# A change to a kernel

A Trainium2 kernel in Tile for eight cores. Each change is traced through the code before it is run; then its result is given, and at the end why.

## The inputs

From the reference program:

~~~python
kernel_name = 'mk_sandwich_d1_jaxref_r8_2f93e9'
_drawn_inputs = setup_float32
def setup_float32(seed: int=0):
    np.random.seed(seed)
    _w = jnp.asarray
    def _L0_attn_setup():
        import math
        import jax, jax.numpy as jnp
        import numpy as np
        N_HEAD = 16
        key = jax.random.key(0)
        k1, k2, k3, k4 = jax.random.split(key, 4)
        B, T, C, R = (4, 256, 128, 64)
        std = 0.02
        return {'hidden_states': jax.random.normal(k1, (B, T, C), dtype=jnp.float32), 'W_basis': jax.random.normal(k2, (R, C), dtype=jnp.float32) * std, 'W_v': jax.random.normal(k3, (C, C), dtype=jnp.float32) * std, 'b_v': jnp.zeros((C,), dtype=jnp.float32), 'W_o': jax.random.normal(k4, (C, C), dtype=jnp.float32) * std, 'b_o': jnp.zeros((C,), dtype=jnp.float32)}
    _L0_attn_in = _L0_attn_setup()
    def _L0_ffn_setup():
        import jax, jax.numpy as jnp
        import numpy as np
        D_IN, D_HID = (128, 512)
        def _ternary(key, shape):
            return jax.random.randint(key, shape, -1, 2).astype(jnp.float32)
        def _tlin(x, w, s):
            return jnp.einsum('bsi,oi->bso', x, w) * s
        key = jax.random.key(0)
        ks = jax.random.split(key, 12)
        inv = lambda fan: 1.0 / np.sqrt(fan).astype(np.float32)
        return {'x': jax.random.normal(ks[0], (4, 256, D_IN), dtype=jnp.float32), 'w1_w': _ternary(ks[1], (D_HID, D_IN)), 'w1_s': jax.random.uniform(ks[2], (D_HID,), dtype=jnp.float32) * inv(D_IN), 'w2_w': _ternary(ks[3], (D_HID, D_IN)), 'w2_s': jax.random.uniform(ks[4], (D_HID,), dtype=jnp.float32) * inv(D_IN), 'h1_w': _ternary(ks[5], (D_HID, D_HID)), 'h1_s': jax.random.uniform(ks[6], (D_HID,), dtype=jnp.float32) * inv(D_HID), 'h2_w': _ternary(ks[7], (D_HID, D_HID)), 'h2_s': jax.random.uniform(ks[8], (D_HID,), dtype=jnp.float32) * inv(D_HID), 'w3_w': _ternary(ks[9], (D_IN, D_HID)), 'w3_s': jax.random.uniform(ks[10], (D_IN,), dtype=jnp.float32) * inv(D_HID)}
    _L0_ffn_in = _L0_ffn_setup()
    _d = {'L0_attn_hidden_states': _L0_attn_in['hidden_states'], 'L0_attn_W_basis': _L0_attn_in['W_basis'], 'L0_attn_W_v': _L0_attn_in['W_v'], 'L0_attn_b_v': _L0_attn_in['b_v'], 'L0_attn_W_o': _L0_attn_in['W_o'], 'L0_attn_b_o': _L0_attn_in['b_o'], 'L0_ffn_w1_w': _L0_ffn_in['w1_w'], 'L0_ffn_w1_s': _L0_ffn_in['w1_s'], 'L0_ffn_w2_w': _L0_ffn_in['w2_w'], 'L0_ffn_w2_s': _L0_ffn_in['w2_s'], 'L0_ffn_h1_w': _L0_ffn_in['h1_w'], 'L0_ffn_h1_s': _L0_ffn_in['h1_s'], 'L0_ffn_h2_w': _L0_ffn_in['h2_w'], 'L0_ffn_h2_s': _L0_ffn_in['h2_s'], 'L0_ffn_w3_w': _L0_ffn_in['w3_w'], 'L0_ffn_w3_s': _L0_ffn_in['w3_s']}
    _x0 = _d['L0_attn_hidden_states']
    _d['L0_attn_hidden_states'] = jax.random.normal(jax.random.fold_in(jax.random.key(0), 1), (8, 1024, 128), dtype=_x0.dtype)
    del _x0
    return _d
def setup_float32(seed=0):
    import zlib
    import numpy as np
    out = dict(_drawn_inputs(seed))
    spreads = {'L0_attn_b_v': (0.0, 0.1), 'L0_attn_b_o': (0.0, 0.1)}
    factors = {}
    for name, (base, spread) in spreads.items():
        noise = np.random.default_rng([zlib.crc32(name.encode()), seed]).standard_normal(out[name].shape)
        drawn = base * np.exp(spread * noise) if base else spread * noise
        out[name] = jnp.asarray(drawn.astype(out[name].dtype))
    for name, factor in factors.items():
        out[name] = (out[name] * factor).astype(out[name].dtype)
    return out
def setup_inputs():
    return {k: jnp.asarray(v).astype(jnp.bfloat16) for k, v in setup_float32(0).items()}
~~~

## The kernel

This version passes the check below.

~~~python
import math
from contextlib import ExitStack
import concourse.bass as bass
import concourse.tile as tile
from concourse import mybir
from concourse.libnrt import PhysicalAddress, get_dma_mask_from_physical, logical_to_physical_core_id
BF = mybir.dt.bfloat16
F32 = mybir.dt.float32
I32 = mybir.dt.int32
ACT = mybir.ActivationFunctionType
ALU = mybir.AluOpType
AX = mybir.AxisListType
ENG = mybir.EngineType
EPS = 1e-5
NEG = -1e30
BASIS_SAFE = 4.0
PIECES = [(0, 4), (4, 6), (6, 7), (7, 8)]
def input_shard_spec():
    rank = ("core_a", "core_b", "hbm")
    spec = {"L0_attn_hidden_states": (rank, None, None)}
    for nm in ("h1", "h2"):
        spec[f"L0_ffn_{nm}_w"] = (rank[1:], rank[0])
        spec[f"L0_ffn_{nm}_s"] = (rank[1:],)
    for nm in ("w1", "w2"):
        spec[f"L0_ffn_{nm}_w"] = (rank[1:], None)
        spec[f"L0_ffn_{nm}_s"] = (rank[1:],)
    return spec
def kernel(tc, ins, outs):
    nc = tc.nc
    x = ins["L0_attn_hidden_states"]
    out = outs[0]
    w = {k[3:]: v for k, v in ins.items()}
    with ExitStack() as es:
        const = es.enter_context(tc.tile_pool(name="const", bufs=1))
        work = es.enter_context(tc.tile_pool(name="work", bufs=4))
        small = es.enter_context(tc.tile_pool(name="small", bufs=8))
        psp = es.enter_context(tc.tile_pool(name="psp", bufs=8, space=bass.MemoryType.PSUM))
        dram = es.enter_context(tc.tile_pool(name="dram", bufs=1, space=bass.MemoryType.DRAM))
        es.enter_context(tc.manual_schedule(engines={ENG.PE, ENG.Activation, ENG.DVE, ENG.Pool, ENG.SP}))
        act, dve = nc.scalar.copy, nc.vector.tensor_copy
        def bank(nm, shape, dt=F32):
            return psp.tile(shape, dt, name=nm, tag="ps")
        x_sb = const.tile([128, 8, 128], BF, name="x_sb")
        xv = x[0].rearrange("(t p) c -> p t c", p=128)
        wb = const.tile([64, 128], BF, name="wb")
        wo = const.tile([128, 128], BF, name="wo")
        wv = const.tile([128, 128], BF, name="wv")
        hn = const.tile([128, 2, 256], BF, name="hn")
        wn = const.tile([128, 2, 128], BF, name="wn")
        w3n = const.tile([128, 512], BF, name="w3n")
        scl = const.tile([128, 4], BF, name="scl")
        vec = {}
        def load_vec(nm):
            vb = const.tile([128, 1], BF, name="vb_" + nm)
            nc.sync.dma_start(out=vb[:], in_=w[nm][:].rearrange("(p t) -> p t", t=1))
            vec[nm] = vb
        nc.scalar.preload_act_table_set("natural_log_exp_and_others")
        nc.sync.dma_start(out=x_sb[:, 0:2, :], in_=xv[:, 0:2, :])
        nc.sync.dma_start(out=x_sb[:, 2:4, :], in_=xv[:, 2:4, :])
        nc.sync.dma_start(out=wb[:], in_=w["attn_W_basis"][:, :])
        nc.sync.dma_start(out=wv[:], in_=w["attn_W_v"][:, :])
        nc.sync.dma_start(out=wo[:], in_=w["attn_W_o"][:, :])
        nc.sync.dma_start(out=x_sb[:, 4:8, :], in_=xv[:, 4:8, :])
        for i, nm in enumerate(("ffn_h1", "ffn_h2", "ffn_w1", "ffn_w2")):
            nc.sync.dma_start(out=scl[:, i:i + 1], in_=w[nm + "_s"][:].rearrange("(p t) -> p t", t=1))
        load_vec("attn_b_v")
        load_vec("attn_b_o")
        for i, nm in enumerate(("ffn_h1", "ffn_h2", "ffn_w1", "ffn_w2")):
            nc.sync.dma_start(out=hn[:, i, :] if i < 2 else wn[:, i - 2, :], in_=w[nm + "_w"][:, :])
        load_vec("ffn_w3_s")
        nc.sync.dma_start(out=w3n[:], in_=w["ffn_w3_w"][:, :])
        mine = const.tile([128, 640], BF, name="mine")
        wall = const.tile([128, 8, 640], BF, name="wall")
        half = nc.scalar.partition_id() // 4
        recvs = [dram.tile([8, (b - a) * 128, 128], BF, name=f"recv{a}") for a, b in PIECES]
        cc = es.enter_context(tc.collective(replica_groups=[list(range(8))], shared_outs=[wall[:]] + [r[:] for r in recvs], sems=1 + len(PIECES)))
        warm = const.tile([128, 512], BF, name="warm")
        nc.vector.memset(warm[:], 0.0)
        ones = const.tile([128, 128], BF, name="ones")
        nc.vector.memset(ones[:], 1.0)
        neg = const.tile([128, 128], BF, name="neg")
        nc.vector.memset(neg[:], -1.0 / 128)
        epst = const.tile([128, 1], F32, name="epst")
        nc.vector.memset(epst[:], EPS)
        mhalf = const.tile([128, 2], F32, name="mhalf")
        nc.vector.memset(mhalf[:], -0.5)
        onef = const.tile([128, 1], F32, name="onef")
        nc.vector.memset(onef[:], 1.0)
        ident = const.tile([128, 128], BF, name="ident")
        nc.gpsimd.affine_select(out=ident[:], in_=ones[:], pattern=[[-1, 128]], compare_op=ALU.is_equal,
                                fill=0.0, base=0, channel_multiplier=1)
        cent = const.tile([128, 128], BF, name="cent")
        nc.gpsimd.affine_select(out=cent[:], in_=neg[:], pattern=[[-1, 128]], compare_op=ALU.not_equal,
                                fill=1.0 - 1.0 / 128, base=0, channel_multiplier=1)
        va = const.tile([128, 8, 130], BF, name="va")
        nc.gpsimd.memset(va[:, :, 128:129], 1.0)
        wps = bank("warmps", [128, 512])
        def keep_warm(n, cols=512):
            for _ in range(n):
                nc.tensor.matmul(wps[:, 0:cols], lhsT=warm[:, 0:128], rhs=warm[:, 0:cols], start=True, stop=True)
        keep_warm(6)
        xT = const.tile([128, 1024], BF, name="xT")
        LT = const.tile([64, 1024], BF, name="LT")
        mv0 = const.tile([128, 8, 2], F32, name="mv0")
        rs0 = const.tile([128, 8], F32, name="rs0")
        lvw = const.tile([128, 192], BF, name="lvw")
        dg = const.tile([128, 8, 128], BF, name="dg")
        def x_stats(t0, t1):
            sts = []
            for t in range(t0, t1):
                st = small.tile([128, 6], F32, name="st0")
                nc.vector.bn_stats(out=st[:], in_=x_sb[:, t, :])
                sts.append(st)
            for t in range(t0, t1):
                nc.vector.bn_aggr(out=mv0[:, t, :], in_=sts[t - t0][:])
        def x_rstd(t0, t1):
            d = rs0[:, t0:t1]
            nc.scalar.activation(out=d, in_=mv0[:, t0:t1, 1], func=ACT.Ln, bias=epst[:])
            nc.scalar.activation(out=d, in_=d, func=ACT.Exp, scale=-0.5)
        def x_diag(t0, t1):
            for t in range(t0, t1):
                nc.vector.tensor_scalar(out=dg[:, t, :], in0=ident[:], scalar1=rs0[:, t:t + 1], scalar2=None, op0=ALU.mult)
        def x_cols(t0, t1):
            ps = bank("xps", [128, 512])
            n = (t1 - t0) * 128
            for u, t in enumerate(range(t0, t1)):
                nc.tensor.matmul(ps[:, u * 128:(u + 1) * 128], lhsT=x_sb[:, t, :], rhs=dg[:, t, :], start=True, stop=True)
            (dve if t0 == 4 else act)(xT[:, t0 * 128:t1 * 128], ps[:, 0:n])
        def latent(t0, t1):
            ps = bank("lps", [64, 512])
            n = (t1 - t0) * 128
            nc.tensor.matmul(ps[:, 0:n], lhsT=lvw[:, 0:64], rhs=xT[:, t0 * 128:t1 * 128], start=True, stop=True)
            nc.scalar.copy(LT[:, t0 * 128:t1 * 128], ps[:, 0:n])
        vps = [None, None]
        def values_bias(c):
            vps[c] = bank("vps", [128, 4, 128])
            for b, m in (("attn_b_v", woT), ("attn_b_o", cent)):
                nc.tensor.matmul(vps[c][:], lhsT=vec[b][:].to_broadcast([128, 128]), rhs=m[:].unsqueeze(1).to_broadcast([128, 4, 128]),
                                 start=b == "attn_b_v", stop=False)
        def values_mm(c):
            for u in range(4):
                t = c * 4 + u
                nc.tensor.matmul(vps[c][:, u, :], lhsT=xT[:, t * 128:(t + 1) * 128], rhs=lvw[:, 64:192], start=False, stop=u == 3)
        aps = bank("aps", [128, 512])
        wbps = bank("wbps", [128, 512])
        woT = const.tile([128, 128], BF, name="woT")
        wbT = const.tile([128, 64], BF, name="wbT")
        junk = const.tile([128, 128], BF, name="junk")
        nm = const.tile([128, 1], F32, name="negm")
        wvc = const.tile([128, 128], BF, name="wvc")
        gram = const.tile([64, 1], F32, name="gram")
        okm = const.tile([1, 1], I32, name="okm")
        def basis_gram():
            nc.tensor.matmul(wbps[0:64, 128:192], lhsT=lvw[:, 0:64], rhs=lvw[:, 0:64], start=True, stop=True)
            nc.scalar.activation(out=junk[0:64, 0:64], in_=wbps[0:64, 128:192], func=ACT.Square, accum_out=gram[:])
        def check_basis():
            nc.tensor.matmul(wbps[0:1, 192:193], lhsT=gram[:], rhs=onef[0:64, :], start=True, stop=True)
            nc.vector.tensor_scalar(out=okm[:], in0=wbps[0:1, 192:193], scalar1=BASIS_SAFE, scalar2=None, op0=ALU.is_le)
        xr = const.tile([128, 8, 128], BF, name="xr")
        xc = const.tile([128, 8, 128], BF, name="xc")
        xrc = const.tile([128, 8, 128], BF, name="xrc")
        xh = const.tile([128, 8, 128], BF, name="xh")
        dsc = const.tile([128, 4, 128], BF, name="dsc")
        def mu_of(c):
            return mv0[:, c * 4:c * 4 + 4, 0].unsqueeze(2).to_broadcast([128, 4, 128])
        def centred_rows(c):
            q = slice(c * 4, c * 4 + 4)
            nc.gpsimd.tensor_tensor(out=xc[:, q, :], in0=x_sb[:, q, :], in1=mu_of(c), op=ALU.subtract)
        def scale_diag():
            nc.gpsimd.tensor_tensor(out=dsc[:], in0=ident[:].unsqueeze(1).to_broadcast([128, 4, 128]),
                                    in1=scl[:].unsqueeze(2).to_broadcast([128, 4, 128]), op=ALU.mult)
        x_stats(0, 2)
        x_rstd(0, 2)
        nc.tensor.matmul(wbps[:, 0:64], lhsT=wb[:], rhs=ident[0:64, 0:64], start=True, stop=True)
        x_stats(2, 4)
        centred_rows(0)
        nc.scalar.activation(out=junk[:], in_=wv[:], func=ACT.Copy, scale=-1.0 / 128, accum_out=nm[:])
        nc.vector.tensor_copy(wbT[:], wbps[:, 0:64])
        x_rstd(2, 4)
        x_diag(0, 2)
        keep_warm(1, 256)
        nc.tensor.matmul(wbps[:, 64:128], lhsT=cent[:], rhs=wbT[:], start=True, stop=True)
        x_cols(0, 2)
        nc.vector.tensor_copy(lvw[:, 0:64], wbps[:, 64:128])
        x_diag(2, 4)
        nc.scalar.activation(out=wvc[:], in_=wv[:], func=ACT.Identity, bias=nm[:])
        nc.tensor.matmul(aps[:, 0:128], lhsT=wo[:], rhs=cent[:], start=True, stop=True)
        keep_warm(1, 384)
        latent(0, 2)
        x_cols(2, 4)
        x_stats(4, 8)
        nc.scalar.copy(woT[:], aps[:, 0:128])
        keep_warm(1, 384)
        x_rstd(4, 8)
        x_diag(4, 8)
        latent(2, 4)
        basis_gram()
        scale_diag()
        nc.tensor.matmul(aps[:, 128:256], lhsT=wvc[:], rhs=woT[:], start=True, stop=True)
        nc.scalar.copy(lvw[:, 64:192], aps[:, 128:256])
        def values(c):
            q = slice(c * 4, c * 4 + 4)
            nc.vector.tensor_copy(va[:, q, 0:128], vps[c][:])
        dw3 = const.tile([128, 128], BF, name="dw3")
        w3T = const.tile([128, 4, 128], BF, name="w3T")
        def share_weights():
            ps = bank("wt", [128, 512])
            for i in range(2):
                for k in range(2):
                    nc.tensor.matmul(ps[:, (i * 2 + k) * 128:(i * 2 + k + 1) * 128], lhsT=hn[:, i, k * 128:(k + 1) * 128], rhs=dsc[:, i, :],
                                     start=True, stop=True)
            pw = bank("wtw", [128, 256])
            for i in range(2):
                nc.tensor.matmul(pw[:, i * 128:(i + 1) * 128], lhsT=wn[:, i, :], rhs=dsc[:, 2 + i, :], start=True, stop=True)
            nc.scalar.copy(mine[:, 0:512], ps[:])
            nc.scalar.copy(mine[:, 512:640], pw[:, bass.ds(half * 128, 128)])
            cc.remote_dma_broadcast_einops(wall[:], mine[:], remote_sem=cc.sems[0], repeat="R p f -> S p R f")
            cc.wait_inc(cc.sems[0], 16, acquire=[wall[:]])
        def hcols(layer, k, o):
            a = layer * 256 + (k % 2) * 128
            return wall[:, (k // 2) * 4 + o, a:a + 128]
        H1, H2 = 0, 1
        def prep_w3(e):
            ps = bank("w3p", [128, 4, 128])
            for i in range(4):
                nc.tensor.matmul(ps[:, i, :], lhsT=w3n[:, i * 128:(i + 1) * 128], rhs=dw3[:], start=True, stop=True)
            e(w3T[:], ps[:])
        pT = const.tile([128, 36 * 128], BF, name="pT")
        GROUPS = [[(0, 0, 1), (1, 0, 2)], [(2, 0, 3)], [(3, 0, 4)], [(4, 0, 4)], [(5, 0, 4)], [(4, 4, 5), (5, 4, 6)],
                  [(6, 0, 4)], [(7, 0, 4)], [(6, 4, 7)], [(7, 4, 8)]]
        pos = {}
        for grp in GROUPS:
            for j, i0, i1 in grp:
                for i in range(i0, i1):
                    pos[j, i] = len(pos) * 128
        def pblk(j, i, n=1):
            return pT[:, pos[j, i]:pos[j, i] + n * 128]
        xT2 = const.tile([128, 1024], BF, name="xT2")
        sall = const.tile([128, 8], F32, name="sall")
        hh = [const.tile([128, 4, 512], BF, name=f"hh{c}") for c in range(2)]
        ys = [None] * 4
        def lcol(t0, t1):
            return LT[:, t0 * 128:t1 * 128]
        def scores(gi):
            sk = bank("sk", [128, 512])
            n = 0
            for j, i0, i1 in GROUPS[gi]:
                for i in range(i0, i1):
                    nc.tensor.matmul(sk[:, n:n + 128], lhsT=lcol(i, i + 1), rhs=lcol(j, j + 1), start=True, stop=True)
                    n += 128
            j, i0, _ = GROUPS[gi][0]
            nc.scalar.activation(out=pblk(j, i0, n // 128), in_=sk[:, 0:n], func=ACT.Exp, scale=0.125)
        def masks(gi):
            for j, i0, i1 in GROUPS[gi]:
                if i1 == j + 1:
                    nc.gpsimd.affine_select(out=pblk(j, j), in_=pblk(j, j), pattern=[[1, 128]], compare_op=ALU.is_ge, fill=0.0, base=0,
                                            channel_multiplier=-1)
        def safe_scores(j, mq, mk):
            m2 = small.tile([128, 2], F32, name="m2")
            nb = (j + 4) // 4
            for b in range(nb):
                i0, i1 = b * 4, min(j + 1, b * 4 + 4)
                sq = bank("sq", [128, 512])
                n = (i1 - i0) * 128
                nc.tensor.matmul(sq[:, 0:n], lhsT=lcol(j, j + 1), rhs=lcol(i0, i1), start=True, stop=i1 <= j)
                if i1 == j + 1:
                    nc.tensor.matmul(sq[:, n - 128:n], lhsT=ident[:], rhs=mq[:], start=False, stop=True)
                nc.vector.tensor_reduce(out=m2[:, b:b + 1], in_=sq[:, 0:n], axis=AX.X, op=ALU.max, negate=True)
            if nb == 2:
                nc.vector.tensor_tensor(out=m2[:, 0:1], in0=m2[:, 0:1], in1=m2[:, 1:2], op=ALU.min)
            dm = work.tile([128, 128], BF, name="dm")
            nc.vector.tensor_scalar(out=dm[:], in0=ident[:], scalar1=m2[:, 0:1], scalar2=None, op0=ALU.mult)
            for b in range(nb):
                i0, i1 = b * 4, min(j + 1, b * 4 + 4)
                sk = bank("sks", [128, 512])
                n = (i1 - i0) * 128
                for i in range(i0, i1):
                    sl = sk[:, (i - i0) * 128:(i - i0 + 1) * 128]
                    nc.tensor.matmul(sl, lhsT=lcol(i, i + 1), rhs=lcol(j, j + 1), start=True, stop=False)
                    nc.tensor.matmul(sl, lhsT=ones[:], rhs=dm[:], start=False, stop=i != j)
                    if i == j:
                        nc.tensor.matmul(sl, lhsT=ident[:], rhs=mk[:], start=False, stop=True)
                nc.scalar.activation(out=pblk(j, i0, i1 - i0), in_=sk[:, 0:n], func=ACT.Exp, scale=0.125)
        def attend(pr):
            if ys[pr] is None:
                ys[pr] = bank("y", [128, 2, 129])
            for u in range(2):
                j = pr * 2 + u
                for i in range(j + 1):
                    nc.tensor.matmul(ys[pr][:, u, :], lhsT=pblk(j, i), rhs=va[:, i, 0:129], start=i == 0, stop=i == j)
        def sums(pr):
            nc.vector.tensor_copy(sall[:, pr * 2:pr * 2 + 2], ys[pr][:, :, 128])
        rsl = [const.tile([128, 2], F32, name=f"rs1{p}") for p in range(4)]
        rsm = [const.tile([128, 2], F32, name=f"rs2{p}") for p in range(4)]
        def pool_rstd(dst, var, eng=None):
            if eng:
                ve = small.tile([128, 2], F32, name="ve")[:, 0:var.shape[-1]]
                eng.tensor_scalar(out=ve, in0=var, scalar1=EPS, scalar2=None, op0=ALU.add)
                var = ve
            nc.gpsimd.tensor_tensor(out=dst, in0=var, in1=mhalf[:, 0:var.shape[-1]], op=ALU.pow)
        def mean_square(dst, src):
            sq = work.tile([128, 128], BF, name="sq")
            nc.scalar.activation(out=sq[:], in_=src, func=ACT.Square, scale=1.0 / math.sqrt(128.0), accum_out=dst)
        def norm1(pr):
            mv = small.tile([128, 2, 2], F32, name="mv1")
            s = sall[:, pr * 2:pr * 2 + 2]
            s2 = small.tile([128, 2], F32, name="s2")
            sts = []
            for u in range(2):
                st = small.tile([128, 6], F32, name="st1")
                nc.vector.bn_stats(out=st[:], in_=ys[pr][:, u, 0:128])
                sts.append(st)
            nc.vector.scalar_tensor_tensor(out=s2[:], in0=s, scalar=EPS, in1=s, op0=ALU.mult, op1=ALU.mult)
            for u in range(2):
                nc.vector.bn_aggr(out=mv[:, u, :], in_=sts[u][:])
            nc.vector.tensor_tensor(out=s2[:], in0=s2[:], in1=mv[:, :, 1], op=ALU.add)
            pool_rstd(rsl[pr][:], s2[:])
        def norm2(pr, by_act):
            var = small.tile([128, 2, 2], F32, name="mv2")
            for u in range(2):
                t = pr * 2 + u
                nc.vector.scalar_tensor_tensor(out=xrc[:, t, :], in0=ys[pr][:, u, 0:128], scalar=rsl[pr][:, u:u + 1], in1=xc[:, t, :],
                                               op0=ALU.mult, op1=ALU.add)
                if by_act:
                    mean_square(var[:, u, 1:2], xrc[:, t, :])
            if not by_act:
                sts = []
                for u in range(2):
                    st = small.tile([128, 6], F32, name="st2")
                    nc.vector.bn_stats(out=st[:], in_=xrc[:, pr * 2 + u, :])
                    sts.append(st)
                for u in range(2):
                    nc.vector.bn_aggr(out=var[:, u, :], in_=sts[u][:])
            pool_rstd(rsm[pr][:], var[:, :, 1], nc.gpsimd if by_act else nc.vector)
        def normed_rows(pr, eng):
            for u in range(2):
                t = pr * 2 + u
                if eng == "dve":
                    nc.vector.tensor_scalar(out=xh[:, t, :], in0=xrc[:, t, :], scalar1=rsm[pr][:, u:u + 1], scalar2=None, op0=ALU.mult)
                else:
                    nc.gpsimd.tensor_tensor(out=xh[:, t, :], in0=xrc[:, t, :], in1=rsm[pr][:, u:u + 1].to_broadcast([128, 128]), op=ALU.mult)
        def normed_cols(pr, eng):
            tp = bank("tp", [128, 256], BF)
            for u in range(2):
                nc.tensor.transpose(tp[:, u * 128:(u + 1) * 128], xh[:, pr * 2 + u, :], ident[:])
            eng(xT2[:, pr * 256:(pr + 1) * 256], tp[:])
        def residual_rows(c):
            q = slice(c * 4, c * 4 + 4)
            nc.gpsimd.tensor_tensor(out=xr[:, q, :], in0=xrc[:, q, :], in1=mu_of(c), op=ALU.add)
        def glu(c):
            cols = slice(c * 512, (c + 1) * 512)
            for o in range(4):
                p1 = bank("p1", [128, 512])
                nc.tensor.matmul(p1[:], lhsT=wall[:, o, 512:640], rhs=xT2[:, cols], start=True, stop=True)
                g = work.tile([128, 512], BF, name="g")
                nc.scalar.activation(out=g[:], in_=p1[:], func=ACT.Silu)
                p2 = bank("p2", [128, 512])
                nc.tensor.matmul(p2[:], lhsT=wall[:, 4 + o, 512:640], rhs=xT2[:, cols], start=True, stop=True)
                nc.vector.tensor_tensor(out=hh[c][:, o, :], in0=p2[:], in1=g[:], op=ALU.mult)
        scores(0)
        masks(0)
        scores(1)
        masks(1)
        scores(2)
        masks(2)
        x_cols(4, 8)
        values_bias(0)
        values_mm(0)
        values(0)
        latent(4, 8)
        check_basis()
        values_bias(1)
        values_mm(1)
        attend(0)
        sums(0)
        norm1(0)
        keep_warm(1, 256)
        attend(1)
        sums(1)
        norm1(1)
        share_weights()
        scores(3)
        norm2(0, False)
        scores(4)
        scores(5)
        masks(5)
        values(1)
        scores(6)
        flag = nc.values_load(okm[0:1, 0:1], engines=[ENG.PE, ENG.Activation, ENG.DVE, ENG.Pool, ENG.SP], min_val=0, max_val=1)
        scores(7)
        norm2(1, False)
        scores(8)
        masks(8)
        scores(9)
        masks(9)
        attend(2)
        normed_rows(0, "dve")
        attend(3)
        with tc.If(flag == 0):
            mq = const.tile([128, 128], BF, name="mq")
            nc.gpsimd.memset(mq[:], 0.0)
            mk = const.tile([128, 128], BF, name="mk")
            nc.gpsimd.affine_select(out=mk[:], in_=mq[:], pattern=[[1, 128]], compare_op=ALU.is_ge,
                                    fill=NEG, base=0, channel_multiplier=-1)
            nc.gpsimd.affine_select(out=mq[:], in_=mq[:], pattern=[[-1, 128]], compare_op=ALU.is_ge,
                                    fill=NEG, base=0, channel_multiplier=1)
            for pr in range(4):
                for u in range(2):
                    safe_scores(pr * 2 + u, mq, mk)
                attend(pr)
            for pr in range(2):
                sums(pr)
                norm1(pr)
                norm2(pr, False)
            normed_rows(0, "dve")
        nc.scalar.preload_act_table_set("silu_and_others")
        normed_cols(0, dve)
        normed_rows(1, "dve")
        normed_cols(1, dve)
        sums(2)
        sums(3)
        centred_rows(1)
        nc.gpsimd.tensor_tensor(out=dw3[:], in0=cent[:], in1=vec["ffn_w3_s"][:].to_broadcast([128, 128]), op=ALU.mult)
        norm1(2)
        norm1(3)
        residual_rows(0)
        o_sb = const.tile([128, 8, 128], BF, name="o_sb")
        a1 = [const.tile([128, 4, 512], BF, name=f"a1{c}") for c in range(2)]
        a2 = [const.tile([128, 4, 512], BF, name=f"a2{c}") for c in range(2)]
        def hidden_mm(src, wT, o, c0, n):
            p = bank("p", [128, 512])
            for k in range(4):
                nc.tensor.matmul(p[:, 0:n], lhsT=hcols(wT, k, o), rhs=src[:, k, c0:c0 + n], start=k == 0, stop=k == 3)
            return p
        def hidden_act(p, dst, o, c0, n):
            nc.scalar.activation(out=dst[:, o, c0:c0 + n], in_=p[:, 0:n], func=ACT.Gelu)
        def hidden(src, wT, dst, c0, n):
            for o in range(4):
                hidden_act(hidden_mm(src, wT, o, c0, n), dst, o, c0, n)
        xr2 = const.tile([128, 6, 128], BF, name="xr2")
        def regroup(t0, t1):
            rows = dram.tile([(t1 - t0) * 128, 128], BF, name=f"rows{t0}")
            nc.sync.dma_start(out=rows[:, :].rearrange("(t p) c -> p t c", p=128), in_=xr[:, t0:t1, :])
            nc.sync.dma_start(out=xr2[:, t0:t1, :], in_=rows[:, :].rearrange("(p u) c -> p u c", p=128))
        def project(t0, t1, piece):
            z = bank("z", [128, 2, 128])
            p0, p1 = piece
            n = p1 - p0
            c = p0 // 4
            a = (p0 % 4) * 128
            for i, t in enumerate(range(t0, t1)):
                for k in range(4):
                    nc.tensor.matmul(z[:, i, :], lhsT=a2[c][:, k, a:a + n * 128][:, t - p0::n], rhs=w3T[:, k, :], start=k == 0, stop=k == 3)
            return z, t0, t1, small.tile([128, 2], F32, name="rs3")
        def stats3(*zs):
            for z, t0, t1, rs in zs:
                n = t1 - t0
                mv = small.tile([128, 2, 2], F32, name="mv3")
                sts = []
                for i in range(n):
                    st = small.tile([128, 6], F32, name="st3")
                    nc.vector.bn_stats(out=st[:], in_=z[:, i, :])
                    sts.append(st)
                for i in range(n):
                    nc.vector.bn_aggr(out=mv[:, i, :], in_=sts[i][:])
                pool_rstd(rs[:, 0:n], mv[:, 0:n, 1], nc.vector)
        def rows3(zr):
            z, t0, t1, rs = zr
            for i, t in enumerate(range(t0, t1)):
                nc.vector.scalar_tensor_tensor(out=o_sb[:, t, :], in0=z[:, i, :], scalar=rs[:, i:i + 1], in1=(xr2 if t < 6 else xr)[:, t, :], op0=ALU.mult, op1=ALU.add)
        def masks_to_root():
            tot = 0
            root = logical_to_physical_core_id(0, 0)
            for r in range(1, 8):
                tot += bin(get_dma_mask_from_physical(logical_to_physical_core_id(r, 0), root)).count("1")
            return tot
        arrivals = masks_to_root()
        def send(pi):
            t0, t1 = PIECES[pi]
            recv = recvs[pi]
            ptc = lambda a: a.rearrange("(p u) c -> p u c", p=128)
            for arm in tc.SwitchCoreId([ENG.Pool, ENG.SP], n=128):
                rank = arm.logical % 8
                if rank:
                    phys = logical_to_physical_core_id(arm.logical - rank, 0)
                    pa = PhysicalAddress.from_phys(phys)
                    cc.remote_dma(ptc(recv[rank]), o_sb[:, t0:t1, :], remote_sem=cc.sems[1 + pi], pid=pa.pnc, routing_id=pa.rid,
                                  dma_engine_mask=get_dma_mask_from_physical(arm.pa.phys, phys))
                else:
                    nc.sync.dma_start(out=ptc(out[0][t0 * 128:t1 * 128, :]), in_=o_sb[:, t0:t1, :])
                    if pi == 0:
                        cc.wait_entry_barrier(synchronizes=[r[:] for r in recvs])
                    cc.wait_inc(cc.sems[1 + pi], arrivals, acquire=[recv[:]])
                    blocks = lambda a: a.rearrange("r (b q) c -> r b (q c)", q=16)
                    nc.sync.dma_start(out=blocks(out[1:8, t0 * 128:t1 * 128, :]), in_=blocks(recv[1:8, :, :]))
        regroup(0, 4)
        glu(0)
        norm2(2, True)
        norm2(3, True)
        normed_rows(2, "dve")
        normed_rows(3, "dve")
        prep_w3(act)
        hidden(hh[0], H1, a1[0], 0, 512)
        normed_cols(2, dve)
        normed_cols(3, dve)
        glu(1)
        residual_rows(1)
        hidden(a1[0], H2, a2[0], 0, 512)
        regroup(4, 6)
        hidden(hh[1], H1, a1[1], 0, 256)
        zs = project(0, 2, (0, 4)), project(2, 4, (0, 4))
        stats3(*zs)
        hidden(a1[1], H2, a2[1], 0, 256)
        rows3(zs[0])
        rows3(zs[1])
        send(0)
        hidden(hh[1], H1, a1[1], 256, 256)
        z4 = project(4, 6, (4, 6))
        stats3(z4)
        hidden(a1[1], H2, a2[1], 256, 128)
        rows3(z4)
        send(1)
        hidden(a1[1], H2, a2[1], 384, 128)
        z6 = project(6, 7, (6, 7))
        stats3(z6)
        z7 = project(7, 8, (7, 8))
        stats3(z7)
        rows3(z6)
        send(2)
        rows3(z7)
        send(3)
~~~

## The check

Each version is built for the chip and then run in the instruction-level simulator with its race detector on. The run must end, and the outputs must be finite and agree with the reference within bounds. A version can fail by a data race, a semaphore race, a deadlock, NaN or inf, wrong values, a read of memory that it has not written, or a refusal by the build. The simulator fills memory that was never written with NaN and refuses most reads of bytes that still belong to an earlier tile. Tile gives a tile its slot at its first write; tiles of one tag take their slots in the order in which the code first writes them, while other ready work may be reordered; a deadlock over slots is found when the kernel is built.

## Change 1, to the kernel above

~~~diff
--- before.py
+++ after.py
@@ -281,12 +281,12 @@
                     if i == j:
                         nc.tensor.matmul(sl, lhsT=ident[:], rhs=mk[:], start=False, stop=True)
                 nc.scalar.activation(out=pblk(j, i0, i1 - i0), in_=sk[:, 0:n], func=ACT.Exp, scale=0.125)
-        def attend(pr):
+        def attend(pr, lo=0, hi=8):
             if ys[pr] is None:
                 ys[pr] = bank("y", [128, 2, 129])
             for u in range(2):
                 j = pr * 2 + u
-                for i in range(j + 1):
+                for i in range(lo, min(j + 1, hi)):
                     nc.tensor.matmul(ys[pr][:, u, :], lhsT=pblk(j, i), rhs=va[:, i, 0:129], start=i == 0, stop=i == j)
         def sums(pr):
             nc.vector.tensor_copy(sall[:, pr * 2:pr * 2 + 2], ys[pr][:, :, 128])
@@ -367,35 +367,34 @@
         values_bias(0)
         values_mm(0)
         values(0)
+        share_weights()
         latent(4, 8)
-        check_basis()
-        values_bias(1)
-        values_mm(1)
         attend(0)
         sums(0)
         norm1(0)
-        keep_warm(1, 256)
+        values_bias(1)
+        values_mm(1)
         attend(1)
         sums(1)
         norm1(1)
-        share_weights()
+        check_basis()
         scores(3)
         norm2(0, False)
         scores(4)
         scores(5)
         masks(5)
-        values(1)
         scores(6)
         flag = nc.values_load(okm[0:1, 0:1], engines=[ENG.PE, ENG.Activation, ENG.DVE, ENG.Pool, ENG.SP], min_val=0, max_val=1)
         scores(7)
-        norm2(1, False)
+        keep_warm(1, 512)
         scores(8)
         masks(8)
         scores(9)
         masks(9)
-        attend(2)
-        normed_rows(0, "dve")
-        attend(3)
+        norm2(1, False)
+        keep_warm(1, 512)
+        attend(2, 0, 4)
+        attend(3, 0, 4)
         with tc.If(flag == 0):
             mq = const.tile([128, 128], BF, name="mq")
             nc.gpsimd.memset(mq[:], 0.0)
@@ -407,16 +406,20 @@
             for pr in range(4):
                 for u in range(2):
                     safe_scores(pr * 2 + u, mq, mk)
-                attend(pr)
+                attend(pr, 0, 4)
             for pr in range(2):
                 sums(pr)
                 norm1(pr)
                 norm2(pr, False)
-            normed_rows(0, "dve")
         nc.scalar.preload_act_table_set("silu_and_others")
+        normed_rows(0, "dve")
+        values(1)
         normed_cols(0, dve)
         normed_rows(1, "dve")
+        attend(2, 4)
+        attend(3, 4)
         normed_cols(1, dve)
+        keep_warm(1, 512)
         sums(2)
         sums(3)
         centred_rows(1)
@@ -427,16 +430,23 @@
         o_sb = const.tile([128, 8, 128], BF, name="o_sb")
         a1 = [const.tile([128, 4, 512], BF, name=f"a1{c}") for c in range(2)]
         a2 = [const.tile([128, 4, 512], BF, name=f"a2{c}") for c in range(2)]
-        def hidden_mm(src, wT, o, c0, n):
-            p = bank("p", [128, 512])
-            for k in range(4):
-                nc.tensor.matmul(p[:, 0:n], lhsT=hcols(wT, k, o), rhs=src[:, k, c0:c0 + n], start=k == 0, stop=k == 3)
-            return p
-        def hidden_act(p, dst, o, c0, n):
-            nc.scalar.activation(out=dst[:, o, c0:c0 + n], in_=p[:, 0:n], func=ACT.Gelu)
+        def hidden_mm(src, wT, order, c0, n):
+            ps = {}
+            for o, k in order:
+                if o not in ps:
+                    ps[o] = bank("p", [128, 512])
+                nc.tensor.matmul(ps[o][:, 0:n], lhsT=hcols(wT, k, o), rhs=src[:, k, c0:c0 + n], start=k == 0, stop=k == 3)
+            return ps
+        def hidden_act(ps, dst, c0, n):
+            for o, p in ps.items():
+                nc.scalar.activation(out=dst[:, o, c0:c0 + n], in_=p[:, 0:n], func=ACT.Gelu)
+        def by_out(*outs_):
+            return [(o, k) for o in outs_ for k in range(4)]
+        def by_in(outs_, ks=range(4)):
+            return [(o, k) for k in ks for o in outs_]
         def hidden(src, wT, dst, c0, n):
             for o in range(4):
-                hidden_act(hidden_mm(src, wT, o, c0, n), dst, o, c0, n)
+                hidden_act(hidden_mm(src, wT, by_out(o), c0, n), dst, c0, n)
         xr2 = const.tile([128, 6, 128], BF, name="xr2")
         def regroup(t0, t1):
             rows = dram.tile([(t1 - t0) * 128, 128], BF, name=f"rows{t0}")
@@ -475,24 +485,39 @@
                 tot += bin(get_dma_mask_from_physical(logical_to_physical_core_id(r, 0), root)).count("1")
             return tot
         arrivals = masks_to_root()
+        def rows_of(a):
+            return a.rearrange("(p u) c -> p u c", p=128)
         def send(pi):
             t0, t1 = PIECES[pi]
-            recv = recvs[pi]
-            ptc = lambda a: a.rearrange("(p u) c -> p u c", p=128)
-            for arm in tc.SwitchCoreId([ENG.Pool, ENG.SP], n=128):
+            for arm in tc.SwitchCoreId([ENG.Pool], n=128):
                 rank = arm.logical % 8
                 if rank:
                     phys = logical_to_physical_core_id(arm.logical - rank, 0)
                     pa = PhysicalAddress.from_phys(phys)
-                    cc.remote_dma(ptc(recv[rank]), o_sb[:, t0:t1, :], remote_sem=cc.sems[1 + pi], pid=pa.pnc, routing_id=pa.rid,
+                    cc.remote_dma(rows_of(recvs[pi][rank]), o_sb[:, t0:t1, :], remote_sem=cc.sems[1 + pi], pid=pa.pnc, routing_id=pa.rid,
                                   dma_engine_mask=get_dma_mask_from_physical(arm.pa.phys, phys))
-                else:
-                    nc.sync.dma_start(out=ptc(out[0][t0 * 128:t1 * 128, :]), in_=o_sb[:, t0:t1, :])
-                    if pi == 0:
+        def store_own(pi):
+            t0, t1 = PIECES[pi]
+            nc.sync.dma_start(out=rows_of(out[0][t0 * 128:t1 * 128, :]), in_=o_sb[:, t0:t1, :])
+        def store_others(pi):
+            t0, t1 = PIECES[pi]
+            blocks = lambda a: a.rearrange("r (b q) c -> r b (q c)", q=16)
+            cc.wait_inc(cc.sems[1 + pi], arrivals, acquire=[recvs[pi][:]])
+            nc.sync.dma_start(out=blocks(out[1:8, t0 * 128:t1 * 128, :]), in_=blocks(recvs[pi][1:8, :, :]))
+        def collect(*pieces):
+            for arm in tc.SwitchCoreId([ENG.Pool, ENG.SP], n=128):
+                if arm.logical % 8 == 0:
+                    if 0 in pieces:
+                        store_own(0)
                         cc.wait_entry_barrier(synchronizes=[r[:] for r in recvs])
-                    cc.wait_inc(cc.sems[1 + pi], arrivals, acquire=[recv[:]])
-                    blocks = lambda a: a.rearrange("r (b q) c -> r b (q c)", q=16)
-                    nc.sync.dma_start(out=blocks(out[1:8, t0 * 128:t1 * 128, :]), in_=blocks(recv[1:8, :, :]))
+                        store_others(0)
+                    else:
+                        store_own(1)
+                        store_others(1)
+                        store_own(2)
+                        store_own(3)
+                        store_others(2)
+                        store_others(3)
         regroup(0, 4)
         glu(0)
         norm2(2, True)
@@ -500,12 +525,16 @@
         normed_rows(2, "dve")
         normed_rows(3, "dve")
         prep_w3(act)
-        hidden(hh[0], H1, a1[0], 0, 512)
+        ps = hidden_mm(hh[0], H1, by_in((0, 1)), 0, 512)
+        hidden_act(ps, a1[0], 0, 512)
+        hidden_act(hidden_mm(hh[0], H1, by_out(2), 0, 512), a1[0], 0, 512)
+        ps3 = hidden_mm(hh[0], H1, by_out(3), 0, 512)
         normed_cols(2, dve)
         normed_cols(3, dve)
         glu(1)
         residual_rows(1)
-        hidden(a1[0], H2, a2[0], 0, 512)
+        hidden_act(ps3, a1[0], 0, 512)
+        hidden_act(hidden_mm(a1[0], H2, by_in(range(4)), 0, 512), a2[0], 0, 512)
         regroup(4, 6)
         hidden(hh[1], H1, a1[1], 0, 256)
         zs = project(0, 2, (0, 4)), project(2, 4, (0, 4))
@@ -520,6 +549,7 @@
         hidden(a1[1], H2, a2[1], 256, 128)
         rows3(z4)
         send(1)
+        collect(0)
         hidden(a1[1], H2, a2[1], 384, 128)
         z6 = project(6, 7, (6, 7))
         stats3(z6)
@@ -529,3 +559,4 @@
         send(2)
         rows3(z7)
         send(3)
+        collect(1, 2, 3)
~~~

### Trace

1. Hunks in order.
 - `attend(pr, lo=0, hi=8)`: the key range becomes a parameter; it touches the `y` banks (tag `ps`), `pT` and `va`.
 - Main order: `share_weights()` moves earlier, `check_basis()` and `values_bias(1)`/`values_mm(1)` move later, and `values(1)` moves past the `If`. `attend(2)` and `attend(3)` become `attend(2, 0, 4)`, `attend(3, 0, 4)` before the `If`.
 - Inside the `If`: `attend(pr, 0, 4)`; `normed_rows(0)` leaves it.
 - After the `If`: `normed_rows(0)`, `values(1)`, `attend(2, 4)`, `attend(3, 4)` and one more `keep_warm`.
 - `hidden_mm` takes an order list and may hold up to four `p` banks.
 - `send` loses its root arm; `store_own`, `store_others` and `collect` take over `cc.sems[1..4]`, `recvs` and `out`.
 - The calls: `by_in((0, 1))`, `ps3` held across `glu(1)`, `collect(0)` and `collect(1, 2, 3)`.

2. Does every (j, i) pair still get visited once on the normal path? `attend(0)` has j = 0, 1 and i up to 1; `attend(1)` has j = 2, 3 and i up to 3. `attend(2, 0, 4)` does i = 0..3 for j = 4 and 5; `attend(2, 4)` does i = 4 for j = 4 and i = 4, 5 for j = 5. `attend(3, ...)` does 0..3, then 4..6 and 4..7. Coverage is complete, and `start=i == 0`, `stop=i == j` fall on the right trips.

3. Are the operands ready? The first halves read `va[:, 0:4]`, written by `values(0)`. The second halves read `va[:, 4:8]`, written by `values(1)`, which now stands before `attend(2, 4)`. Column 128 comes from the memset of `va[:, :, 128:129]`. Each `pblk(j, i)` is written by `scores(0)` to `scores(9)`, all earlier. These reads close.

4. Now the bits in the `y` bank. `bank("y", [128, 2, 129])` is 2 × 129 × 4 = 1032 bytes per partition, so u = 0 (columns 0..128) and u = 1 (columns 129..257) share one 2 KiB bank and all four quadrants. By the Trainium skill's PSUM page, a matmul that opens a group clears the written-bits of the whole bank in the quadrants it writes, and a later non-opening matmul overwrites wherever a bit is clear. Does the split leave a group open across such a clear?

5. Trips of `attend(2, 0, 4)` in PE order:
 - u = 0, j = 4, i = 0: `start=True`, all bits of the bank cleared, columns 0..128 overwritten and their bits set.
 - i = 1, 2, 3: add into columns 0..128; `stop` is False since i never equals 4.
 - u = 1, j = 5, i = 0: `start=True`, all bits cleared again, those of columns 0..128 included; columns 129..257 written and set.
 - i = 1, 2, 3: add into columns 129..257.

 Then `attend(2, 4)`, u = 0, j = 4, i = 4: `start=False`, the bits of columns 0..128 are clear, so the product replaces the sum of i = 0..3. For u = 1, i = 4 and 5 add properly, because their bits are still set.

6. Could anything set those bits again in between? The only matmuls that write `ys[2]` are in `attend`; the extra `keep_warm` writes `wps`, a different live tile. VectorE does not change the bits. In the old order u = 0 ran to `stop` before u = 1 opened, so the clear harmed nothing: finished data remain and only bits go. The split removes that protection.

7. Pair 3 runs alike: j = 6 loses i = 0..3 when j = 7 opens; its i = 4 overwrites, then 5 and 6 add. Thus token blocks 4 and 6 attend only to keys from 512 on. If the safe branch is taken, `attend(2, 0, 4)` in it opens in the same u order, so it does not rescue the sum.

8. Does normalisation hide this? Column 128 loses the same terms, so numerator and denominator agree with each other, but the average is over different keys. Block 4 averages at most 128 keys where up to 640 are due. The factor from `norm1` scales the row to unit variance, so a changed direction of the attention row enters `xrc` at full size, where it is added to the centred input. The error is large, finite, and on every core. The exponential products stay positive, so no division by zero arises.

9. Would a slot deadlock come first, at build? Through the `If`, the live tiles are `wps`, `vps[1]` and `ys[0..3]`: six of eight. `safe_scores` uses one `sq` or `sks` at a time, each freed by the DVE reduce or the ACT exp, so two slots serve. `wbps` ends at `check_basis`, before `scores(3)`. After the `If`, `tp` finds slots too.

10. `ps3` stays live over `normed_cols(2)`, `normed_cols(3)` and `glu(1)`. `y2` and `y3` end in `norm2`, earlier on DVE. The remaining slots rotate: `p1` is freed by Silu ahead of `hidden_act(ps3, ...)` on ACT, `p2` by DVE. `by_in(range(4))` then takes four `p` banks, each with its own group, so its interleaving over k is harmless: different banks, no shared clear. No slot cycle appears.

11. Flag: `check_basis` writes `okm` before `values_load`. `share_weights` reads `dsc` from the earlier `scale_diag` and `hn`, `wn` from the loads. `normed_rows(0)` after the `If` reads `xrc` and `rsm[0]`, written by `norm2(0, False)` on either path.

12. `collect`: piece 0 keeps the entry barrier before its `wait_inc`; pieces 1, 2, 3 each wait once on their own semaphore for `arrivals`, with `acquire=[recvs[pi][:]]` before the DMA that reads. `send(pi)` follows each `rows3`, and every store of `o_sb` follows those writes. Nothing in the printed lines makes root wait for an arrival that depends on a later root send. The internals of `cc` are not printed.

13. Weighing: by the page's rule the partial sums of j = 4 and j = 6 are overwritten on every schedule, since PE keeps its matmul order. No earlier refusal, race or hang was found. The forecast is a run that ends with finite outputs that miss the reference in the rows of token blocks 4 and 6.

Verdict before the run: it gives wrong values (chance of passing: 4 in 100).

### Result

The version deadlocked.

~~~text
concourse.bass_interp.DeadlockException: Deadlock detected!
Tile sq_489 (needed by I-478, BassTileConditionalBlock from kernel.py::398) is waiting for a slot of tag 'ps' of pool 'psp' (bufs=8); only 6 of that tag's slots are held (by vps_347, warmps_171, y_331, y_354, y_460, y_469), but this control-flow block can't start until as many are free as its body uses.
If the tiles on a line above must be live at the same time, raise bufs= for their tag or give some of them another tag.
Core 0, ins I-738, InstLoadActFuncSet from kernel.py::414 deadlocked waiting for instruction I-478, BassTileConditionalBlock from kernel.py::398 to start in instruction I-738
Core 0, ins I-739, InstTensorScalarPtr from kernel.py::339 deadlocked waiting for instruction I-713, InstTensorTensor from kernel.py::300 to complete in instruction I-739
Core 0, ins I-739, InstTensorScalarPtr from kernel.py::339 deadlocked waiting for instruction I-703, InstTensorScalarPtr from kernel.py::322 to complete in instruction I-739
Core 0, ins I-739, InstTensorScalarPtr from kernel.py::339 deadlocked waiting for instruction I-478, BassTileConditionalBlock from kernel.py::398 to start in instruction I-739
Core 0, ins I-740, InstTensorScalarPtr from kernel.py::339 deadlocked waiting for instruction I-713, InstTensorTensor from kernel.py::300 to complete in instruction I-740
Core 0, ins I-740, InstTensorScalarPtr from kernel.py::339 deadlocked waiting for instruction I-704, InstTensorScalarPtr from kernel.py::322 to complete in instruction I-740
Core 0, ins I-740, InstTensorScalarPtr from kernel.py::339 deadlocked waiting for instruction I-739, InstTensorScalarPtr from kernel.py::339 to start in instruction I-740
Core 0, ins I-741, InstTensorCopy from kernel.py::203 deadlocked waiting for instruction I-740, InstTensorScalarPtr from kernel.py::339 to start in instruction I-741
[cut]
~~~

## Trying a fix

The message says that the `If` block cannot start with six of eight `ps` slots held: `warmps_171`, four `y` tiles and `vps_347`. Step 9 counted the same six, but supposed that two free slots serve the body. The passing version entered the same body with five held, because `values(1)` had already copied `vps[1]` out. The change moved that copy behind the `If`, so the slot's release waits for the block and the block waits for the slot. The cut remainder is not needed. `values(1)` has to run before the `If`; placed last there, it leaves the other moves intact. Step 5's fault must go too: one zero matmul opens both halves of each `y` bank, and all products then add, on either path.

~~~diff
--- before.py
+++ after.py
@@ -285,8 +285,10 @@
             if ys[pr] is None:
                 ys[pr] = bank("y", [128, 2, 129])
+            if lo == 0:
+                nc.tensor.matmul(ys[pr][:], lhsT=warm[:, 0:128], rhs=warm[:, 0:258].rearrange("p (u c) -> p u c", u=2), start=True, stop=False)
             for u in range(2):
                 j = pr * 2 + u
                 for i in range(lo, min(j + 1, hi)):
-                    nc.tensor.matmul(ys[pr][:, u, :], lhsT=pblk(j, i), rhs=va[:, i, 0:129], start=i == 0, stop=i == j)
+                    nc.tensor.matmul(ys[pr][:, u, :], lhsT=pblk(j, i), rhs=va[:, i, 0:129], start=False, stop=u == 1 and i == j)
         def sums(pr):
             nc.vector.tensor_copy(sall[:, pr * 2:pr * 2 + 2], ys[pr][:, :, 128])
@@ -396,4 +398,5 @@
         attend(2, 0, 4)
         attend(3, 0, 4)
+        values(1)
         with tc.If(flag == 0):
             mq = const.tile([128, 128], BF, name="mq")
@@ -414,5 +417,4 @@
         nc.scalar.preload_act_table_set("silu_and_others")
         normed_rows(0, "dve")
-        values(1)
         normed_cols(0, dve)
         normed_rows(1, "dve")
~~~

With `vps[1]` released, five slots are held at the `If`, the count with which the same body started before the change. The zero matmul sets the bits of all 258 columns, so both halves keep their partial sums across the split, and on the chip `attend(pr, 0, 4)` in the block opens them afresh. It takes no slot. The main risk is a fault that the deadlock hid in the new `collect` arms or the held `p` banks; their orders read as sound. Chance of passing: 80 in 100.

The patched version deadlocked.

~~~text
concourse.bass_interp.DeadlockException: Deadlock detected!
Tile sq_494 (needed by I-483, BassTileConditionalBlock from kernel.py::401) is waiting for a slot of tag 'ps' of pool 'psp' (bufs=8); only 5 of that tag's slots are held (by warmps_171, y_331, y_355, y_462, y_472), but this control-flow block can't start until as many are free as its body uses.
If the tiles on a line above must be live at the same time, raise bufs= for their tag or give some of them another tag.
Core 0, ins I-747, InstLoadActFuncSet from kernel.py::417 deadlocked waiting for instruction I-483, BassTileConditionalBlock from kernel.py::401 to start in instruction I-747
Core 0, ins I-748, InstTensorScalarPtr from kernel.py::341 deadlocked waiting for instruction I-722, InstTensorTensor from kernel.py::302 to complete in instruction I-748
[cut]
~~~

### A second try, on top of the first

The first try's patch fell short: `vps_347` is gone from the list, yet five slots are still held, by `warmps_171` and the four `y` tiles. Its recount of the passing version was wrong. There the last `keep_warm` stood before `attend(2)`, so `wps` was free as well and the `If` started with four held and four free. The change put a `keep_warm(1, 512)` after `normed_cols(1, dve)`, behind the `If`; that late use keeps `wps` live across it and leaves three slots. The body's `sq` and `sks` tiles likely need four. Binding `wps` to a fresh bank just before that late call ends the old tile ahead of the `If` and keeps the matmul. `values(1)` must stay before the `If`, since either tile alone blocks it.

~~~diff
--- before.py
+++ after.py
@@ -422,4 +422,5 @@
         attend(3, 4)
         normed_cols(1, dve)
+        wps = bank("warmps2", [128, 512])
         keep_warm(1, 512)
         sums(2)
~~~

Only the four `y` tiles are now live across the `If`, as in the passing version, so its body finds the same four free slots. `keep_warm` looks `wps` up when called and gets the new tile. After the `If` that tile joins four `y` tiles and two `tp` tiles, seven of eight at most. What remains is the risk of a fault further on, in the held `p` banks or `collect`. Chance of passing: 83 in 100.

The patched version passed the check.

The check passes, so four free slots satisfy the block; the patched version was not run on a chip. For the check the patch cures the fault. It gives up the place of `values(1)` behind the `If`; the late `keep_warm` stays. No run tested the zero matmul alone.

"`values(1)` must stay" is too strict. A body that uses fewer slots would also do. By the same count, so would moving `values_bias(1)` and `values_mm(1)` behind the `If` together with it, since no product before or in the block reads `va[:, 4:8]`. "That tile joins four `y` tiles" counts two too many: `ys[0]` and `ys[1]` are last used in the block, so only `ys[2]` and `ys[3]` stay live after it.

## Why change 1 failed

The message states the rule: a control-flow block starts only when as many slots of the tag are free as its body uses. Three free slots failed and four passed, so the need is four. In the version before the change, the last uses of `vps[1]` and `wps` stood ahead of the `If`.

The second fault follows the Trainium skill's PSUM page: an opening matmul clears the written-bits of the whole bank in its quadrants.

On a chip. The build stops while the instructions are being ordered, so no program exists and nothing reaches a chip.

The trace in hindsight. Step 9 went wrong. It counted "six of eight" correctly, then assumed that "two slots serve" because each `sq` or `sks` is freed by its reader. That treats the block's tiles as slots taken one by one, with no check of what must be free before the block starts. The printed order showed the danger: `values(1)` and a `keep_warm` stand behind the `If`, so each holds a slot across it that was free there before.

Step 10's "No slot cycle appears" holds for the banks that it lists, which the passing patch leaves as they were, but not for the version as a whole. Step 13's "No earlier refusal, race or hang was found" falls with step 9, and so do the forecast of "a run that ends with finite outputs" and the verdict of wrong values.

Steps 4 to 7 name a second fault that this build never reached. By the printed rule it holds: opening u = 1 clears the bits of u = 0, and the later matmul overwrites. The patched version does not have it, because one zero matmul opens the whole `y` region before either half adds.

To carry over. When a change moves the last use of a pool tile from before a Tile `If` to after it, count the tag's slots held across the block and compare the free ones with what the body uses, without assuming that its loop tiles are recycled one at a time. When a split accumulation shares a bank with another group, check which matmul opens the bank.
